# A change to a kernel

A Trainium2 kernel in raw Bass. Each change is traced through the code before it is run; then its result is given, and at the end why.

## The inputs

The reference program's inputs, by name, type and shape:

~~~text
x: float32 [50000, 160]
src: int32 [50000]
dst: int32 [50000]
edge_attr_10: float32 [50000, 10]
edge_attr_4: float32 [50000, 4]
edge_attr_8: float32 [50000, 8]
node_vec1: float32 [50000, 1]
L0_gnn_W1_s: float32 [64, 64]
L0_gnn_W1_v: float32 [32, 32]
L0_gnn_fc_w1: float32 [8, 64]
L0_gnn_fc_b1: float32 [64]
L0_gnn_fc_w2: float32 [64, 192]
L0_gnn_fc_b2: float32 [192]
L0_gnn_W2_s: float32 [96, 96]
L0_gnn_W2_v: float32 [96, 32]
L0_gnn_Wsc_s: float32 [64, 96]
L0_gnn_Wsc_v: float32 [32, 32]
L1_gnn_W_si0: float32 [64, 64]
L1_gnn_W_si1: float32 [32, 32]
L1_gnn_W_l1_0: float32 [64, 64]
L1_gnn_W_l1_1: float32 [32, 32]
L1_gnn_W_l2_00: float32 [64, 64]
L1_gnn_W_l2_10: float32 [32, 64]
L1_gnn_W_l2_01: float32 [64, 32]
L1_gnn_W_l2_11: float32 [32, 32]
L1_gnn_W_fc1: float32 [10, 100]
L1_gnn_W_fc2: float32 [100, 192]
~~~

## The kernel

This version passes the check below. Parts that the changes do not touch are left out, as marked.

~~~python
from contextlib import ExitStack
import numpy as np
import concourse.bass as bass
from concourse import mybir
F32 = mybir.dt.float32
I32 = mybir.dt.int32
BF16 = mybir.dt.bfloat16
ALU = mybir.AluOpType
ACT = mybir.ActivationFunctionType
AX = mybir.AxisListType
N = 50000
E = 50000
P = 128
MUL0, MUL1 = 64, 32
VEC = 3 * MUL1
D = MUL0 + VEC
SW = MUL0 + MUL1
BLOCKS = 4 * SW // P
WN = 2 * MUL0 + 2 * MUL1
W_SV, W_VV, W_SS, W_VS = 0, MUL0, SW, SW + MUL0
NT = 100
TILES = N // NT
PAIR = 2
NB = TILES // PAIR
RING = 8
ROW = 392
EP = P * ROW
CHUNKS = EP // P
REC = 6
LISTED = 512
TC = LISTED // P
EPS = 1e-5
PARTS = 3
HALF = P // PAIR
PARTS_X = 3
XW = PARTS_X * HALF
HE = PARTS_X * P
HN = PARTS_X * NT
AHEAD, BEHIND = 3, 9
# ... lines 40 to 45 stand in the diff
    def freed(self, depth):
        return self.n if self.serial else self.n - depth + 1
    def freed_m(self, depth):
        return self.m if self.serial else self.m - depth + 1
def main_turn(b):
    if not 0 <= b < NB:
        return None
    return Turn(b, b, b // RING, b % RING, b % 2, PAIR, False)
def run_steps(step, begin=0):
    for s in range(begin, NB + BEHIND + 1):
        step(lambda k: main_turn(s - k))
def out_cols(outw):
    def col(feature):
        return 0 if feature < SW else outw + (feature // SW - 1) * MUL1
    return [(col(k * P), col((k + 1) * P - 1) + MUL1) for k in range(BLOCKS)]
def hold(eng, sem, count):
    if isinstance(count, int) and count <= 0:
        return
    eng.wait_ge(sem, count)
def wait_apart(eng, sem, count, passed):
    if isinstance(count, int) and count <= 0:
        return
    eng.wait_ge(sem, count)
    eng.sem_inc(passed, 1)
def build(nc, x, node_a, node_col, edge_rec, dst_rows, dst_next, row_last, ee, wts, out):
    xmid = nc.dram_tensor("xmid", [N, D], F32, kind="Internal").ap()
    sources = nc.dram_tensor("sources", [2, N, D], F32, kind="Internal").ap()
    long_tab = nc.dram_tensor("long_tab", [LISTED, 4], I32, kind="Internal").ap()
    nf = ee[0].shape[0]
    ee_parts = nc.dram_tensor("ee_parts", [PARTS * nf, EP], BF16, kind="Internal").ap()
    long_num = nc.dram_tensor("long_num", [1, 1], I32, kind="Internal").ap()
    with ExitStack() as ctx:
        def sb(name, shape, dt=F32):
            return ctx.enter_context(nc.sbuf_tensor(name, shape, dt))
        def ps(name, shape, dt=F32):
            return ctx.enter_context(nc.psum_tensor(name, shape, dt))
        def sem(name):
            return ctx.enter_context(nc.semaphore(name))
# ... lines 84 to 87 left out
        w = {name: sb("w_" + name, list(ap.shape)) for name, ap in wts.items()}
        fc1_parts = sb("fc1_parts", [PARTS * PARTS * nf + PARTS, wts["fc1_0"].shape[1]], BF16)
        one_rows = sb("one_rows", [P, P], BF16)
        b2_parts = sb("b2_parts", [P, WN], BF16)
        S1 = RING + 1
        win = sb("win", [P, S1, PAIR, REC], I32)
        starts = sb("starts", [TC, P], I32)
        tile_i = sb("tile_i", [P, TC], I32)
        bound = sb("bound", [P, 2 * TC])
        full = sb("full", [P, 2 * TC])
        low = sb("low", [P, 2 * TC])
        steps = sb("steps", [P, CHUNKS])
# ... lines 100 to 102 left out
        s_list = sem("s_list")
# ... lines 104 to 107 left out
        ee_sb = sb("ee_sb", [SW, S1, PAIR, 2 * P], BF16)
        xg = sb("xg", [P, S1, PAIR, XW])
        xn = sb("xn", [P, S1, PAIR, XW])
        xo = sb("xo", [P, S1, PAIR, XW])
# ... lines 112 to 123 left out
        ev = sb("ev", [P, S1, PAIR, 2, D])
        he = sb("he", [P, 2, PARTS_X, PAIR, HALF])
        hn = sb("hn", [P, 2, PARTS_X, PAIR, HALF])
        she = sb("she", [P, S1, PAIR, 4])
        hT = sb("hT", [P, S1, HE + HN])
        hid = sb("hid", [P, 2, PAIR, P])
        xw_sb = sb("xw_sb", [P, 2, PAIR, D + WN])
        pw = sb("pw", [P, PAIR, MUL0])
        qv = sb("qv", [P, PAIR, 3, MUL1])
        tv = sb("tv", [P, 2, PAIR, MUL1])
        msg = sb("msg", [P, 2, PAIR, 4, SW])
        base = sb("base", [P, 1])
        base_i = sb("base_i", [P, 1], I32)
        dst_f = sb("dst_f", [P, 1])
        sel = sb("sel", [P, 2, PAIR, NT])
        aggT = sb("aggT", [P, 2, PAIR, BLOCKS, NT])
        fe = sb("fe", [P, 2, PAIR, 2 * SW])
        a_sb = sb("a_sb", [NT, TILES])
        long_a = sb("long_a", [NT, 1])
        hT_ps = ps("hT_ps", [P, PAIR, 512])
        xw_ps = ps("xw_ps", [P, PAIR, 512])
        agg_ps = ps("agg_ps", [P, PAIR, 512])
# ... lines 146 to 151 stand in the diff
    w, wts = v["w"], v["wts"]
    ident, iota_n, neghalf, zeros = v["ident"], v["iota_n"], v["neghalf"], v["zeros"]
    xn, xg, ee_sb, b2_parts, one_rows = v["xn"], v["xg"], v["ee_sb"], v["b2_parts"], v["one_rows"]
    dst_rows, dst_next, row_last = v["dst_rows"], v["dst_next"], v["row_last"]
    ee, ee_parts, fc1_parts = v["ee"], v["ee_parts"], v["fc1_parts"]
    long_tab, starts, agg_ps = v["long_tab"], v["starts"], v["agg_ps"]
    nf = ee[0].shape[0]
    e_buf = v["ev"][:, :, :, :, :].rearrange("p s j k c -> p (s j k c)")[:, 0:nf * ROW].rearrange("p (f r) -> p f r", r=ROW)
    e_parts = (v["hT"][:, :, :].rearrange("p s c -> p (s c)")[:, 0:PARTS * nf * ROW // 2].bitcast(BF16)
               .rearrange("p (g r) -> p g r", r=ROW))
    tile_i, bound, full, low, steps, ones, upper = (v[k] for k in ("tile_i", "bound", "full", "low", "steps", "ones", "upper"))
    iv = sb("iv", [P, 4 * P], I32)
    step_i = sb("step_i", [P, CHUNKS], I32)
    last_i = sb("last_i", [P, P], I32)
    d_i = sb("d_i", [P, 2, ROW], I32)
    scr = sb("scr", [P, 2, ROW])
    full_i = sb("full_i", [P, 2 * TC], I32)
    found_i = sb("found_i", [P, 2 * TC, ROW], I32)
    part = sb("part", [P, 2 * TC])
    bad = sb("bad", [P, 1])
    ok = v["ok"]
    dflt = sb("dflt", [1, 4], I32)
    w_parts = sb("w_parts", [nf + 1, PARTS, wts["fc1_0"].shape[1]], BF16)
    b_parts = sb("b_parts", [1, PARTS, WN], BF16)
    s_last = sem("s_last")
    s_order = sem("s_order")
    s_ee = sem("s_ee")
    s_cast = sem("s_cast")
    s_rest = sem("s_rest")
    s_parts = sem("s_parts")
    s_wparts = sem("s_wparts")
    s_stack = sem("s_stack")
    s_iota = sem("s_iota")
    s_ones = sem("s_ones")
    s_w = sem("s_w")
    s_vec = v["s_vec"]
    s_full = sem("s_full")
    s_found = [sem(f"s_found{k}") for k in range(2)]
    s_to_pe, s_from_pe = v["s_to_pe"], v["s_from_pe"]
    s_list = v["s_list"]
    nw = len(w)
    count = v["links"]
    eh = [slice(0, nf // 2), slice(nf // 2, nf)]
    with nc.Block() as block:
        @block.sync
        def _(sp):
            sp.dma_start(last_i[:, :], row_last.partition_broadcast(P)).then_inc(s_last, 16)
            sp.dma_start(e_buf[:, :, :], ee[0].rearrange("f (p r) -> p f r", p=P)).then_inc(s_ee, 16)
            sp.dma_start(d_i[:, 0, :], dst_rows).then_inc(s_order, 16)
            sp.dma_start(d_i[:, 1, :], dst_next).then_inc(s_order, 16)
            for name in w:
                sp.dma_start(w[name][:, :], wts[name]).then_inc(s_w, 16)
            sp.dma_start(v["a_sb"][:, :], v["node_a"]).then_inc(s_w, 16)
            sp.wait_ge(s_iota, 5)
            sp.dma_start(long_tab[0:1, :], dflt[:, :]).then_inc(s_list, 16)
            for g in range(PARTS):
                sp.wait_ge(s_cast, 2 * (g + 1))
                sp.dma_start(ee_parts[g * nf:(g + 1) * nf, :].rearrange("f (p r) -> p f r", p=P), e_parts[:, g * nf:(g + 1) * nf, :]).then_inc(s_parts, 16)
            sp.wait_ge(s_list, 16)
            sp.wait_ge(s_parts, 16 * PARTS)
            sp.wait_ge(s_stack, 16 * (PARTS * PARTS + PARTS + PARTS * PAIR))
        @block.scalar
        def _(act):
            act.wait_ge(s_ones, 1)
            act.copy(ee_sb[:, :, :, :].rearrange("p s j (h e) -> p (s j h) e", h=2),
                     one_rows[0:SW, :].unsqueeze(1).to_broadcast([SW, 2 * PAIR * (RING + 1), P]))
            act.wait_ge(s_ee, 16)
            for g in range(PARTS):
                for k in range(2):
                    hold(act, s_rest, 2 * (g - 1) + k + 1)
                    act.copy(e_parts[:, g * nf + k * nf // 2:g * nf + (k + 1) * nf // 2, :], e_buf[:, eh[k], :]).then_inc(s_cast, 1)
            act.wait_ge(s_wparts, 1)
            for g in range(PARTS):
                for i in range(PARTS):
                    at = (g * PARTS + i) * nf
                    act.dma_start(fc1_parts[at:at + nf, :], w_parts[0:nf, g, :]).then_inc(s_stack, 16)
                at = PARTS * PARTS * nf + g
                act.dma_start(fc1_parts[at:at + 1, :], w_parts[nf:nf + 1, g, :]).then_inc(s_stack, 16)
                for j in range(PAIR):
                    act.dma_start(b2_parts[j * HALF + g:j * HALF + g + 1, :], b_parts[:, g, :]).then_inc(s_stack, 16)
        @block.gpsimd
        def _(pool):
            pool.iota(tile_i[:, :], pattern=[[P, TC]], base=0, channel_multiplier=1).then_inc(s_iota, 1)
            pool.memset(one_rows[:, :], 1.0).then_inc(s_ones, 1)
            pool.iota(iv[:, 0:P], pattern=[[1, P]], base=0, channel_multiplier=-1).then_inc(s_iota, 1)
            pool.iota(iv[:, P:P + PAIR * NT], pattern=[[1, PAIR * NT]], base=0, channel_multiplier=0).then_inc(s_iota, 1)
            pool.iota(step_i[:, :], pattern=[[P, CHUNKS]], base=0, channel_multiplier=0).then_inc(s_iota, 1)
            pool.memset(neghalf[:, :], -0.5)
            pool.memset(zeros[:, :], 0.0)
            pool.memset(dflt[:, 0:2], 0)
            pool.memset(dflt[:, 2:3], 1)
            pool.memset(dflt[:, 3:4], 0).then_inc(s_iota, 1)
            pool.memset(xn[:, :, :, D:XW], 0.0)
            pool.memset(xg[:, :, :, D:XW], 0.0)
            pool.memset(v["mv"][:, :, :, :, :], 0.0)
            pool.wait_ge(s_full, 1)
            for k in range(2 * TC):
                pool.indirect_dma_start(out=found_i[:, k, :], out_offset=None, in_=dst_rows,
                                        in_offset=bass.IndirectOffsetOnAxis(ap=full_i[:, k:k + 1], axis=0)).then_inc(s_found[k // TC], 16)
        @block.vector
        def _(dve):
            def link(ins):
                count[0] += 1
                ins.then_inc(s_vec, 1)
                dve.wait_ge(s_vec, count[0])
            def remainder(g):
                for k in range(2):
                    dve.wait_ge(s_cast, 2 * g + k + 1)
                    dve.tensor_tensor(e_buf[:, eh[k], :], e_buf[:, eh[k], :], e_parts[:, g * nf + k * nf // 2:g * nf + (k + 1) * nf // 2, :],
                                      ALU.subtract).then_inc(s_rest, 1)
            dve.wait_ge(s_iota, 1)
            dve.tensor_scalar(bound[:, 0:TC], tile_i[:, :], float(NT), None, ALU.mult)
            link(dve.tensor_scalar(bound[:, TC:2 * TC], tile_i[:, :], float(NT), float(NT), ALU.mult, ALU.add))
            dve.wait_ge(s_last, 16)
            for k in range(2 * TC):
# ... lines 267 to 270 left out
            dve.wait_ge(s_iota, 4)
# ... lines 272 to 307 left out
            for k in range(2 * TC):
                dve.wait_ge(s_found[k // TC], 16 * TC)
                link(dve.tensor_scalar(scr[:, k % 2, :], found_i[:, k, :], bound[:, k:k + 1], 0.0, ALU.is_lt, ALU.add,
                                       accum_out=part[:, k:k + 1]))
            link(dve.scalar_tensor_tensor(out=low[:, :], in0=full[:, :], scalar=float(ROW), in1=part[:, :],
# ... lines 313 to 315 left out
            dve.tensor_scalar(low[:, :], low[:, :], ok[:, 0:1], None, ALU.mult).then_inc(s_to_pe, 1)
            dve.wait_ge(s_from_pe, 2)
            dve.tensor_copy(starts[:, :], agg_ps[0:TC, 1, 0:P])
        @block.tensor
        def _(pe):
            pe.wait_ge(s_to_pe, 1)
            pe.matmul(agg_ps[:, 0, 0:1], ones[:, :], bad[:, :], start=True, stop=True).then_inc(s_from_pe, 1)
            pe.wait_ge(s_to_pe, 2)
            pe.transpose(agg_ps[0:TC, 1, 0:P], low[:, 0:TC], ident[:, :]).then_inc(s_from_pe, 1)
class LongTiles:
    def __init__(self, nc, sb, sem, v):
        self.agg_ps, self.long_tab, self.long_num = v["agg_ps"], v["long_tab"], v["long_num"]
        self.tile_i, self.bound, self.low, self.steps, self.ones, self.upper, self.ok = (
            v[k] for k in ("tile_i", "bound", "low", "steps", "ones", "upper", "ok"))
        self.scr = sb("scr_long", [P, CHUNKS])
        self.num = sb("num", [P, TC])
        self.chunks = sb("chunks", [P, TC])
        self.flag = sb("flag", [P, TC])
        self.pos = sb("pos", [P, TC])
        self.run = sb("run", [P, TC + 1])
        self.rec = sb("rec", [P, TC, 4])
        self.rec_i = sb("rec_i", [P, TC, 4], I32)
        self.pos_i = sb("pos_i", [P, TC], I32)
        self.tot_i = sb("tot_i", [P, 1], I32)
        self.s_list = v["s_list"]
# ... lines 341 to 346 stand in the diff
            count[0] += 1
            ins.then_inc(self.s_vec, 1)
            dve.wait_ge(self.s_vec, count[0])
        low, num, chunks, flag, pos, run, rec, bound, ok = self.low, self.num, self.chunks, self.flag, self.pos, self.run, self.rec, self.bound, self.ok
        link(dve.tensor_tensor(num[:, :], low[:, TC:2 * TC], low[:, 0:TC], ALU.subtract))
        for k in range(TC):
            link(dve.tensor_scalar(self.scr[:, :], self.steps[:, :], num[:, k:k + 1], 0.0, ALU.is_lt, ALU.add,
                                   accum_out=chunks[:, k:k + 1]))
        link(dve.tensor_scalar(chunks[:, :], chunks[:, :], -float(CHUNKS), ok[:, 0:1], ALU.add, ALU.mult))
        link(dve.tensor_scalar(chunks[:, :], chunks[:, :], float(CHUNKS), None, ALU.add))
        link(dve.tensor_scalar(flag[:, :], chunks[:, :], 1.5, None, ALU.is_gt))
        link(dve.tensor_scalar(pos[:, :], bound[:, 0:TC], float(N) - 0.5, None, ALU.is_lt))
        dve.tensor_tensor(flag[:, :], flag[:, :], pos[:, :], ALU.mult).then_inc(self.s_to_pe, 1)
        dve.wait_ge(self.s_from_pe, 3)
        link(dve.memset(run[:, 0:1], 0.0))
        for k in range(TC):
            link(dve.tensor_tensor(run[:, k + 1:k + 2], run[:, k:k + 1], self.agg_ps[:, 1, P + k:P + k + 1], ALU.add))
        link(dve.tensor_tensor(pos[:, :], run[:, 0:TC], self.agg_ps[:, 1, 0:TC], ALU.add))
        link(dve.tensor_scalar(pos[:, :], pos[:, :], -2.0 * LISTED, None, ALU.add))
        link(dve.tensor_tensor(pos[:, :], pos[:, :], flag[:, :], ALU.mult))
        link(dve.tensor_scalar(pos[:, :], pos[:, :], 2.0 * LISTED, None, ALU.add))
        dve.tensor_copy(self.pos_i[:, :], pos[:, :])
        link(dve.tensor_scalar(run[:, TC:TC + 1], run[:, TC:TC + 1], 1.0, None, ALU.max))
        dve.tensor_copy(self.tot_i[:, :], run[:, TC:TC + 1])
        dve.tensor_copy(rec[:, :, 0], self.tile_i[:, :])
        dve.tensor_copy(rec[:, :, 1], low[:, 0:TC])
        dve.tensor_copy(rec[:, :, 2], chunks[:, :])
        link(dve.tensor_copy(rec[:, :, 3], bound[:, 0:TC]))
        dve.tensor_copy(self.rec_i[:, :, :], rec[:, :, :]).then_inc(self.s_rec, 1)
    def tensor(self, pe):
        pe.wait_ge(self.s_to_pe, 3)
        pe.matmul(self.agg_ps[:, 1, 0:TC], self.upper[:, :], self.flag[:, :], start=True, stop=True)
        pe.matmul(self.agg_ps[:, 1, P:P + TC], self.ones[:, :], self.flag[:, :], start=True, stop=True).then_inc(self.s_from_pe, 1)
    def sync(self, sp):
        sp.wait_ge(self.s_rec, 1)
        sp.dma_start(self.long_num, self.tot_i[0:1, :]).then_inc(self.s_list, 16)
    def gpsimd(self, pool, k):
        if k == 0:
            pool.wait_ge(self.s_rec, 1)
# ... lines 386 to 394 stand in the diff
    ident, iota_n, neghalf, zeros = v["ident"], v["iota_n"], v["neghalf"], v["zeros"]
    win, starts, ee_sb, xg, xn, xo = v["win"], v["starts"], v["ee_sb"], v["xg"], v["xn"], v["xo"]
    st, mv, ve, rs, nmr, he, hn, she = v["st"], v["mv"], v["ve"], v["rs"], v["nmr"], v["he"], v["hn"], v["she"]
    hT, hid, xw_sb, pw, qv, tv, msg = v["hT"], v["hid"], v["xw_sb"], v["pw"], v["qv"], v["tv"], v["msg"]
    base, base_i, sel, aggT, fe = v["base"], v["base_i"], v["sel"], v["aggT"], v["fe"]
    st2, mv2, ve2, rs2, nmr2, h2, hT2, ev = (v[k] for k in ("st2", "mv2", "ve2", "rs2", "nmr2", "h2", "hT2", "ev"))
    hT_ps, xw_ps, agg_ps, out_ps = v["hT_ps"], v["xw_ps"], v["agg_ps"], v["out_ps"]
    sources, a_sb, long_a, node_col = v["sources"], v["a_sb"], v["long_a"], v["node_col"]
    xw = D + WN
    pre_ps = hT_ps[:, :, 0:2 * D].rearrange("p j (k c) -> p j k c", k=2)
    near_ps, far_ps, hT2_ps = hT_ps[:, 0, 0:HE + NT], hT_ps[:, 1, 0:2 * NT], hT_ps[:, 1, 2 * NT:2 * NT + HN]
    if first:
        hid_ps = out_ps[:, 0, 2 * SW:2 * SW + P]
        w_ps = xw_ps[:, :, 0:xw]
    else:
        hid_ps = xw_ps[:, 1, 0:PAIR * P].rearrange("p (j e) -> p j e", j=PAIR)
        w_ps = xw_ps[:, 0, 0:PAIR * WN].rearrange("p (j c) -> p j c", j=PAIR)
    sums_ps = [agg_ps, agg_ps if first else hT_ps]
    rows_ps = [out_ps] if first else [out_ps[:, h, 0:PAIR * D].rearrange("p (j c) -> p j c", j=PAIR) for h in range(2)]
    deep = 1 if first else 2
    edge_rec, long_tab, long_num, ee = v["edge_rec"], v["long_tab"], v["long_num"], v["ee_parts"] if layer == 0 else v["ee"][1]
    nrow = ee.shape[0]
    krad = PARTS * nrow + PARTS if first else SW
    ee_all = ee_sb[:, :, :, 0:P] if first else ee_sb[:, :, :, :].bitcast(F32)
    fc1 = v["fc1_parts"] if first else w["fc1_"]
    hidden = 64 if first else 100
    one_rows, b2_parts = v["one_rows"], v["b2_parts"]
    S1 = RING + 1
    long_tiles = v["long_tiles"]
    outw = SW if first else MUL0
    def sem(name):
# ... lines 426 to 432 stand in the diff
    raw_stats = sem_first("raw_stats")
    mv_ready = sem_first("mv_ready")
    ve_ready = sem_first("ve_ready")
    rs_ready = sem_first("rs_ready")
    he_ready = sem_first("he_ready")
    nmr_ready = sem_first("nmr_ready")
    raw_stats2 = sem_first("raw_stats2")
    mv2_ready = sem_first("mv2_ready")
    ve2_ready = sem_first("ve2_ready")
    rs2_ready = sem_first("rs2_ready")
    nmr2_ready = sem_first("nmr2_ready")
    h2_ready = sem_first("h2_ready")
    hT2_done = sem_first("hT2_done")
    hT2_copied = sem_first("hT2_copied")
    pre_done = sem_first("pre_done")
    ev_ready = sem_first("ev_ready")
    she_ready = sem_first("she_ready")
    hn_ready = sem_first("hn_ready")
    xo_ready = sem_first("xo_ready")
    hT_done = sem_first("hT_done")
# ... lines 453 to 465 left out
    sel_ready = sem("sel_ready")
    agg_done = sem("agg_done")
    agg_closed = sem("agg_closed")
    aggT_copied = sem("aggT_copied")
    out_done = sem("out_done")
    gates_ready = sem_first("gates_ready")
    gated_ready = sem_first("gated_ready")
    rows_ready = sem("rows_ready")
    base_added = None if first else sem("base_added")
    base_in = sem("base_in")
    passed = sem("passed")
    per_store = 48 if first else 16
    def node_attr(t, j):
        return long_a[:, 0:1] if t.serial else a_sb[:, t.n * PAIR + j:t.n * PAIR + j + 1]
    def harmonics(t):
        return she[:, t.slot, 0:t.tiles, :] if first else win[:, t.slot, 0:t.tiles, 2:REC].bitcast(F32)
    def rows_of(dram, t):
        return dram[bass.ds(t.n * (PAIR * NT), PAIR * NT), :].rearrange("(j p) c -> p j c", p=NT)
    def in_parts(row):
        return row.rearrange("p (c m) -> p c m", c=PARTS_X)
    def wait_hT(eng, done, t, behind):
        eng.wait_ge(done, t.n + 1 if t.serial else min(t.n + behind + 1, NB))
# ... lines 488 to 497 stand in the diff
                chunk(Turn(before + NB, f + NB, before, RING, 0, 1, True), record, j)
# ... lines 499 to 504 stand in the diff
            def load_tile(t, j, start):
                sp.dma_start(win[:, t.slot, j, :], edge_rec[bass.ds(start, P), :]).then_inc(win_in[t.slot], 16)
                rows = ee[:, bass.ds(start, P)]
                if first:
                    rows = rows.unsqueeze(0).to_broadcast([PARTS, nrow, P])
                sp.dma_start(ee_all[0:PARTS * nrow if first else nrow, t.slot, j, :], rows).then_inc(win_in[t.slot], 16)
            cols = new_dram.shape[1]
            def load_waits(t):
                hold(sp, sel_ready, t.freed(RING))
                if first:
                    hold(sp, she_ready, t.freed(RING))
                    hold(sp, xo_ready, t.freed(RING))
                else:
                    hold(sp, msg_ready, t.freed(RING))
                hold(sp, hid_done, t.freed(RING))
            def step(T):
# ... lines 521 to 526 stand in the diff
                        sp.load(regs, starts[k:k + 1, c:c + RING * PAIR])
                    first_edge = [sp.snap(regs[t.slot * PAIR + j], min_val=0, max_val=EP - P) for j in range(PAIR)]
                    load_waits(t)
                    for j in range(PAIR):
                        load_tile(t, j, first_edge[j])
                    if first:
                        sp.dma_start(xn[0:NT, t.slot, :, 0:D], rows_of(node_rows, t)).then_inc(xn_in[t.slot], 16)
                if (t := T(0)) and not first:
# ... lines 535 to 555 stand in the diff
                    sp.dma_start(ev[0:NT, RING, 0, 0, :], node_rows[bass.ds(tile * NT, NT), :]).then_inc(xn_in[RING], 16)
                    sp.dma_start(ev[0:NT, RING, 0, 1, :], sources[1, bass.ds(tile * NT, NT), :]).then_inc(xn_in[RING], 16)
                return tile, start
            def chunk(t, record, j):
                tile, start = record
                sp.wait_ge(agg_done, t.n)
                load_waits(t)
                load_tile(t, 0, sp.snap(edge, min_val=0, max_val=EP - P))
                sp.reg_add(edge, edge, P)
# ... lines 565 to 570 stand in the diff
                    for k in range(2):
# ... lines 572 to 577 stand in the diff
                wait_apart(pool, win_in[t.slot], (t.uses + 1) * (32 * t.tiles), passed)
                wait_apart(pool, he_ready if first else msg_ready, t.freed(RING), passed)
                for j in range(t.tiles):
                    pool.indirect_dma_start(out=xg[:, t.slot, j, 0:D], out_offset=None, in_=edge_rows,
                                            in_offset=bass.IndirectOffsetOnAxis(ap=win[:, t.slot, j, 0:1], axis=0)
                                            ).then_inc(xg_in[t.slot], 16)
            def rstd(t):
                b = t.tiles
                hold(pool, hn_ready, t.freed(2))
                hold(pool, she_ready, t.freed(2))
                wait_apart(pool, mv_ready, t.n + 1, passed)
                pool.tensor_scalar(ve[:, :, 0:b], mv[:, t.half, :, 0:b, 1], EPS, None, ALU.add).then_inc(ve_ready, 1)
                pool.wait_ge(ve_ready, t.n + 1)
                pool.tensor_tensor(rs[:, t.half, :, 0:b], ve[:, :, 0:b],
                                   neghalf[:, 0:2 * b].rearrange("p (a b) -> p a b", a=2), ALU.pow).then_inc(rs_ready, 1)
            def rstd2(t):
                b = t.tiles
                hold(pool, h2_ready, t.freed_m(2))
                hold(pool, nmr2_ready, t.freed_m(2))
                wait_apart(pool, mv2_ready, t.m + 1, passed)
                pool.tensor_scalar(ve2[:, 0:b], mv2[:, t.half, 0:b, 1], EPS, None, ALU.add).then_inc(ve2_ready, 1)
                pool.wait_ge(ve2_ready, t.m + 1)
                pool.tensor_tensor(rs2[:, t.half, 0:b], ve2[:, 0:b], neghalf[0:NT, 0:b], ALU.pow).then_inc(rs2_ready, 1)
            def step(T):
                if t := T(-1):
                    gather(t)
                if (u := T(LIST_AT)) and first and u.n < TC:
                    long_tiles.gpsimd(pool, u.n)
# ... lines 606 to 609 left out
            run_steps(step, -1)
# ... lines 611 to 619 left out
        def _(dve):
            def stats(t):
# ... lines 622 to 624 left out
                for k, (rows, r) in enumerate(((xg, P), (xn, NT))):
                    for j in range(b):
                        ins = dve.bn_stats(st[0:r, t.half, k, j, :], rows[0:r, t.slot, j, 0:D])
# ... lines 628 to 636 left out
            def edge_h(t):
# ... lines 638 to 641 left out
                mean = mv[:, t.half, 0, 0:b, 0:1].unsqueeze(1).to_broadcast([P, PARTS_X, b, HALF])
                dve.tensor_tensor(he[:, t.half, :, 0:b, :], xg[:, t.slot, 0:b, :].rearrange(parts, c=PARTS_X), mean,
                                  ALU.subtract).then_inc(he_ready, 1)
            def residual(t):
                b = t.tiles
                if not t.serial:
                    hold(dve, stored[t.slot], t.uses * per_store)
                dve.wait_ge(hn_ready, t.n + 1)
                parts = "p j (c m) -> p j c m"
                dve.tensor_tensor(xo[0:NT, t.slot, 0:b, :].rearrange(parts, c=PARTS_X), xn[0:NT, t.slot, 0:b, :].rearrange(parts, c=PARTS_X),
                                  hn[0:NT, t.half, :, 0:b, :].rearrange("p c j m -> p j c m"), ALU.add).then_inc(xo_ready, 1)
            def add_base(t):
                b = t.tiles
                dve.wait_ge(xn_in[t.slot], (t.m - (NB - 1)) * 32 if t.serial else (t.uses + 1) * 32)
                if not t.serial:
                    hold(dve, stored[t.slot], t.uses * per_store)
                dve.tensor_tensor(xo[0:NT, t.slot, 0:b, 0:D], ev[0:NT, t.slot, 0:b, 0, :], ev[0:NT, t.slot, 0:b, 1, :],
                                  ALU.add).then_inc(base_added, 1)
            def scales(t):
# ... lines 661 to 666 left out
                hold(dve, scaled_ready, t.freed(RING))
                dve.tensor_tensor(she[:, t.slot, 0:b, :], win[:, t.slot, 0:b, 2:REC].bitcast(F32), r.unsqueeze(2).to_broadcast([P, b, 4]),
                                  ALU.mult).then_inc(she_ready, 1)
            def one_hot(t):
                b = t.tiles
                dve.wait_ge(win_in[t.slot], (t.uses + 1) * (32 * b))
                hold(dve, agg_done, t.freed(2))
                if t.serial:
                    dve.wait_ge(base_set, t.m - (NB - 1))
                    dve.tensor_copy(dst_f[:, :], win[:, t.slot, 0, 1:2]).then_inc(dst_ready, 1)
                    dve.wait_ge(dst_ready, t.uses + 1)
                    ins = dve.tensor_scalar(sel[:, t.half, 0, :], iota_n[:, 0, :], dst_f[:, 0:1], base[:, 0:1], ALU.subtract, ALU.is_equal)
                else:
                    rows = win[:, t.slot, 0:b, 1:2].to_broadcast([P, b, NT])
                    ins = dve.scalar_tensor_tensor(out=sel[:, t.half, 0:b, :], in0=iota_n[:, 0:b, :], scalar=float(t.n * PAIR * NT), in1=rows,
                                                   op0=ALU.add, op1=ALU.is_equal)
                ins.then_inc(sel_ready, 1)
            def operands(t):
                b = t.tiles
                xs = xw_sb[:, t.half, 0:b, 0:D] if first else xg[:, t.slot, 0:b, 0:D]
                x_s = xs[:, :, 0:MUL0]
                x_v = xs[:, :, MUL0:D].rearrange("p j (c m) -> p j c m", c=3)
                wt = xw_sb[:, t.half, 0:b, D:D + WN]
                e1 = harmonics(t)[:, :, 1:4].unsqueeze(3)
                return b, x_s, x_v, wt, e1
            def products(t):
# ... lines 693 to 696 left out
                else:
                    dve.wait_ge(xg_in[t.slot], (t.uses + 1) * (16 * b))
                    dve.wait_ge(win_in[t.slot], (t.uses + 1) * (32 * b))
# ... lines 700 to 703 left out
                dve.tensor_tensor(msg[:, t.half, 0:b, 1:4, 0:MUL0], pw[:, 0:b, :].unsqueeze(2).to_broadcast([P, b, 3, MUL0]),
# ... lines 705 to 707 left out
            def messages(t):
# ... lines 709 to 713 left out
                dve.tensor_tensor(msg[:, t.half, 0:b, 1:4, MUL0:SW], x_v,
                                  wt[:, :, W_VS:WN].unsqueeze(2).to_broadcast([P, b, 3, MUL1]), ALU.mult)
# ... lines 716 to 718 left out
            def gated_vectors(t):
# ... lines 720 to 723 left out
                dve.tensor_tensor(g[:, :, SW:2 * SW].rearrange("p j (c m) -> p j c m", c=3),
                                  o[:, :, SW:2 * SW].rearrange("p j (c m) -> p j c m", c=3),
                                  g[:, :, 0:MUL1].unsqueeze(2).to_broadcast([NT, b, 3, MUL1]), ALU.mult).then_inc(gated_ready, 1)
            def new_rows(t):
                b = t.tiles
                if first:
# ... lines 730 to 732 left out
                    dve.tensor_tensor(xo[0:NT, t.slot, 0:b, 0:D], xo[0:NT, t.slot, 0:b, 0:D], g[:, :, MUL1:2 * SW],
                                      ALU.add).then_inc(rows_ready, 1)
                else:
                    dve.wait_ge(out_done, t.m + 1)
                    dve.wait_ge(base_added, t.m + 1)
                    for j in range(b):
                        ins = dve.scalar_tensor_tensor(out=xo[0:NT, t.slot, j, 0:D], in0=rows_ps[t.half][0:NT, j, :],
                                                       scalar=node_attr(t, j), in1=xo[0:NT, t.slot, j, 0:D],
                                                       op0=ALU.mult, op1=ALU.add)
                    ins.then_inc(rows_ready, 1)
            def stats2(t):
                dve.wait_ge(rows_ready, t.m + 1)
                for j in range(t.tiles):
                    ins = dve.bn_stats(st2[:, j, :], xo[0:NT, t.slot, j, 0:D])
# ... lines 747 to 760 left out
            def step(T):
# ... lines 762 to 788 left out
            if first:
                long_tiles.vector(dve)
            run_steps(step)
            def load(f):
                dve.wait_ge(base_in, f * 32 + 32)
                dve.tensor_scalar(base[:, 0:1], base_i[:, :], -1.0, None, ALU.mult).then_inc(base_set, 1)
# ... lines 795 to 816 left out
            second_pass(dve, load, chunk, finish)
        @block.scalar
        def _(act):
# ... lines 820 to 835 left out
            def copy_hT(t):
                b = t.tiles
                act.wait_ge(hT_done, t.n + 1)
                hold(act, out_done, t.freed_m(RING))
                hold(act, xw_done, t.freed(RING))
                act.activation(hT[:, t.slot, 0:HE + NT], near_ps, ACT.Relu)
                act.copy(hT[:, t.slot, HE + NT:HE + HN], far_ps).then_inc(hT_copied, 1)
            def copy_xw(t):
# ... lines 844 to 846 left out
                if first:
                    act.copy(xw_sb[:, t.half, 0:b, 0:D + W_SS], xw_ps[:, 0:b, 0:D + W_SS]).then_inc(xw_copied, 1)
                    act.wait_ge(she_ready, t.n + 1)
                else:
                    act.copy(xw_sb[:, t.half, 0:b, D:D + W_SS], w_ps[:, 0:b, 0:W_SS]).then_inc(xw_copied, 1)
                    act.wait_ge(win_in[t.slot], (t.uses + 1) * (32 * b))
                for j in range(b):
                    ins = act.activation(xw_sb[:, t.half, j, D + W_SS:D + WN], w_ps[:, j, xw - SW:xw] if first else w_ps[:, j, W_SS:WN],
                                         ACT.Copy, scale=harmonics(t)[:, j, 0:1])
                ins.then_inc(scaled_ready, 1)
            def copy_agg(t):
                b = t.tiles
                if t.serial:
                    act.wait_ge(agg_closed, t.m - (NB - 1))
# ... lines 861 to 873 left out
            def store(t):
                act.wait_ge(rows_ready, t.m + 1)
                act.dma_start(rows_of(new_dram, t), xo[0:NT, t.slot, :, 0:D]).then_inc(stored[t.slot], 16)
            def node_h2(t):
                act.wait_ge(nmr2_ready, t.m + 1)
                hold(act, hT2_done, t.freed_m(1))
                for j in range(t.tiles):
                    ins = act.activation(h2[:, :, j, :], in_parts(xo[0:NT, t.slot, j, :]), ACT.Relu, bias=nmr2[:, t.half, j:j + 1],
                                         scale=rs2[:, t.half, j:j + 1])
                ins.then_inc(h2_ready, 1)
            def copy_hT2(t):
                b = t.tiles
                act.wait_ge(hT2_done, t.m + 1)
                wait_hT(act, hT_done, t, PRE - 2)
                hold(act, pre_done, t.freed_m(1))
                act.copy(hT2[:, :], hT2_ps).then_inc(hT2_copied, 1)
            def scale_pre(t):
                act.wait_ge(pre_done, t.m + 1)
                for j in range(t.tiles):
                    ins = act.activation(ev[0:NT, t.slot, j, :, :], pre_ps[0:NT, j, :, :], ACT.Copy, scale=node_attr(t, j))
                ins.then_inc(ev_ready, 1)
            def step(T):
                if (t := T(PRE)) and first:
                    copy_hT2(t)
                if (t := T(2)) and first:
                    copy_hT(t)
                if t := T(4):
                    copy_agg(t)
                if (t := T(7)) and first:
                    node_h2(t)
                if (t := T(1)) and first:
                    node_h(t)
                if (t := T(PRE)) and first:
                    scale_pre(t)
                if t := T(5):
                    gates(t)
                if t := T(2):
# ... lines 911 to 916 stand in the diff
            def chunk(t, record, j):
                hidden_act(t)
                if first:
                    node_h(t)
                    copy_hT(t)
                copy_xw(t)
            def finish(t, record, f):
                copy_agg(t)
                gates(t)
                if first:
                    node_h2(t)
                    copy_hT2(t)
                    act.wait_ge(base_in, f * 32 + 32)
                    scale_pre(t)
            second_pass(act, lambda f: None, chunk, finish)
        @block.tensor
        def _(pe):
            def pair_cols(rows):
                return rows.rearrange("p j m -> p (j m)")
            def tile_rows(j):
# ... lines 937 to 939 left out
            def transposes(t):
                hold(pe, hT_copied, t.freed(1))
                hold(pe, ev_ready, t.m if t.serial else t.n - (PRE - 1) + 1)
# ... lines 943 to 950 left out
            def radial(t):
                pe.wait_ge(win_in[t.slot], (t.uses + 1) * (32 * t.tiles))
# ... lines 953 to 955 left out
                for j in range(t.tiles):
                    if first:
                        ins = pe.matmul(hid_ps, fc1[:, j * HALF:j * HALF + P], ee_all[0:krad, t.slot, j, :], start=j == 0, stop=j == t.tiles - 1)
                    else:
                        ins = pe.matmul(hid_ps[0:fc1.shape[1], j, :], fc1[:, :], ee_all[0:krad, t.slot, j, :], start=True, stop=True)
                ins.then_inc(hid_done, 1)
            def edges(t):
# ... lines 963 to 966 left out
                if first:
                    for c in range(PARTS_X):
                        c0, c1 = c * MUL0, min((c + 1) * MUL0, D)
# ... lines 970 to 972 left out
                    for j in range(t.tiles):
                        r = tile_rows(j)
                        pe.matmul(w_ps[:, j, D:D + WN], one_rows[r, :], b2_parts[r, :], start=True, stop=False)
                for j in range(t.tiles):
                    if first:
                        r = tile_rows(j)
                        ins = pe.matmul(w_ps[:, j, D:D + WN], hid[r, t.half, 0, :], w["fc2_"][r, :], start=False, stop=True)
# ... lines 980 to 982 left out
            def sums(t):
                flat = msg[:, :, :, :, :].rearrange("p h j c m -> p h j (c m)")
                pe.wait_ge(msg_ready, t.n + 1)
                pe.wait_ge(sel_ready, t.n + 1)
# ... lines 987 to 993 left out
            def outputs(t):
                pe.wait_ge(aggT_copied, t.m + 1)
                hold(pe, rows_ready, t.freed_m(deep))
                if first:
                    pe.wait_ge(hid_ready, t.n + 1 if t.serial else min(t.n + BESIDE, NB))
                rows = rows_ps[0 if first else t.half]
                for j in range(t.tiles):
                    for k, (c0, c1) in enumerate(out_cols(outw)):
                        fresh = k == 0 and (first or j == 0)
                        ins = pe.matmul(rows[0:NT, j, c0:c1], aggT[:, t.half, j, k, :], w[f"out{k}_"][:, :],
# ... lines 1004 to 1012 left out
            def transposes2(t):
                pe.wait_ge(h2_ready, t.m + 1)
                hold(pe, hT2_copied, t.freed_m(1))
                hold(pe, ev_ready, t.m)
                wait_hT(pe, hT_copied, t, PRE - 3)
# ... lines 1018 to 1020 left out
            def pre(t):
                pe.wait_ge(hT2_copied, t.m + 1)
                wait_hT(pe, hT_copied, t, PRE - 2)
                for c in range(PARTS_X):
                    c0, c1 = c * MUL0, min((c + 1) * MUL0, D)
# ... lines 1026 to 1031 left out
            def step(T):
# ... lines 1033 to 1036 left out
                if (t := T(PRE)) and first:
# ... lines 1038 to 1046 left out
            if first:
                long_tiles.tensor(pe)
            run_steps(step)
            def load(f):
                pe.wait_ge(aggT_copied, f + NB)
                pe.matmul(agg_ps[:, 0, 0:BLOCKS * NT], zeros[:, 0:P], zeros[:, 0:BLOCKS * NT], start=True, stop=False, skip_group_check=True)
# ... lines 1053 to 1065 left out
            second_pass(pe, load, chunk, finish)
def kernel(**inputs):
# ... lines 1068 to 1073 left out
    xa = np.zeros((N, D), np.float32)
# ... lines 1075 to 1077 left out
    arrays["node_a"] = a["node_vec1"].reshape(TILES, NT).T
    arrays["node_col"] = a["node_vec1"]
    edge_rec = np.zeros((EP, REC), np.int32)
    edge_rec[:, 1] = N
    edge_rec[:E, 0] = a["src"]
    edge_rec[:E, 1] = a["dst"]
    edge_rec[:E, 2:] = a["edge_attr_4"].view(np.int32)
    arrays["edge_rec"] = edge_rec
    dst = np.full((EP + 1,), N, np.int32)
    dst[:E] = a["dst"]
    arrays["dst_rows"] = dst[:EP].reshape(P, ROW)
    arrays["dst_next"] = dst[1:].reshape(P, ROW)
    arrays["row_last"] = dst[:EP].reshape(P, ROW)[:, ROW - 1]
    for layer, name in enumerate(("edge_attr_8", "edge_attr_10")):
        t = np.zeros((a[name].shape[1], EP), np.float32)
        t[:, :E] = a[name].T
        arrays[f"ee{layer}"] = t
# ... lines 1095 to 1098 left out
    def out_blocks(layer, scalars, vectors):
        outw = scalars.shape[1]
# ... lines 1101 to 1104 left out
        return {f"out{k}_{layer}": t[k * P:(k + 1) * P, c0:c1] for k, (c0, c1) in enumerate(out_cols(outw))}
# ... lines 1106 to 1108 left out
    def below(m):
        t = np.zeros((SW, m.shape[1]), np.float32)
        t[:m.shape[0]] = m
# ... lines 1112 to 1132 left out
    ap = {k[3:]: nc.dram_tensor(k, v.shape, mybir.dt.from_np(v.dtype), kind="ExternalInput").ap() for k, v in arrays.items()}
    out = nc.dram_tensor("out", (N, D), F32, kind="ExternalOutput").ap()
    build(nc, ap["x"], ap["node_a"], ap["node_col"], ap["edge_rec"], ap["dst_rows"], ap["dst_next"], ap["row_last"], [ap["ee0"], ap["ee1"]],
# ... lines 1136 to 1138 left out
    res = np.zeros((N, D), np.float32)
# ... lines 1140 to 1142 left out
~~~

## The check

Each version is built for the chip and then run in the instruction-level simulator with its race detector on. The run must end, and the outputs must be finite and agree with the reference within bounds. A version can fail by a data race, a semaphore race, a deadlock, NaN or inf, wrong values, a read of memory that it has not written, or a refusal by the build. The simulator fills memory that was never written with NaN and refuses most reads of bytes that still belong to an earlier tile.

## Change 1, to the kernel above

~~~diff
--- before.py
+++ after.py
@@ -40,6 +40,7 @@
 PRE = 8
 BESIDE = 4
 LIST_AT = 40
+LAST = 6
 class Turn:
     def __init__(self, n, m, uses, slot, half, tiles, serial):
         self.n, self.m, self.uses, self.slot, self.half, self.tiles, self.serial = n, m, uses, slot, half, tiles, serial
@@ -146,6 +147,7 @@
         out_ps = ps("out_ps", [P, PAIR, 512])
         setup(nc, ctx, sb, sem, dict(locals()))
         long_tiles = LongTiles(nc, sb, sem, dict(locals()))
+        win_sems = [[sem(f"win_in{k}_{layer}") for k in range(S1)] for layer in range(2)]
         for layer, (node_rows, edge_rows, new_dram) in enumerate([(x, x, xmid), (xmid, sources[0], out)]):
             one_layer(nc, ctx, layer, node_rows, edge_rows, new_dram, dict(locals()))
 def setup(nc, ctx, sb, sem, v):
@@ -341,6 +343,8 @@
         self.s_vec, self.links, self.s_to_pe, self.s_from_pe = v["s_vec"], v["links"], v["s_to_pe"], v["s_from_pe"]
         self.s_rec = sem("s_rec")
         self.s_scat = sem("s_scat")
+        self.s_table = sem("s_table")
+        self.table = v["ev"][P - 1:P].rearrange("p s j k c -> p (s j k c)")[:, 0:4 * LISTED + 1].bitcast(I32)
     def vector(self, dve):
         count = self.links
         def link(ins):
@@ -386,9 +390,16 @@
         pool.indirect_dma_start(out=self.long_tab, out_offset=bass.IndirectOffsetOnAxis(ap=self.pos_i[:, k:k + 1], axis=0),
                                 in_=self.rec_i[:, k, :], in_offset=None,
                                 bounds_check=LISTED - 1, oob_is_err=False).then_inc(self.s_scat, 16)
-    def listed(self, eng):
-        eng.wait_ge(self.s_list, 32)
-        eng.wait_ge(self.s_scat, 16 * TC)
+    def copy_list(self, sp):
+        sp.wait_ge(self.s_list, 32)
+        sp.wait_ge(self.s_scat, 16 * TC)
+        sp.dma_start(self.table[:, 0:4 * LISTED], self.long_tab.rearrange("a b -> (a b)").unsqueeze(0)).then_inc(self.s_table, 16)
+        sp.dma_start(self.table[:, 4 * LISTED:4 * LISTED + 1], self.long_num).then_inc(self.s_table, 16)
+    def count(self, eng):
+        eng.wait_ge(self.s_table, 32)
+        return eng.value_load(self.table[:, 4 * LISTED:4 * LISTED + 1], min_val=1, max_val=TILES)
+    def field(self, eng, f, k, low, high):
+        return eng.value_load(self.table[:, bass.ds(f * 4 + k, 1)], min_val=low, max_val=high)
 def one_layer(nc, ctx, layer, node_rows, edge_rows, new_dram, v):
     first = layer == 0
     w = {k[:-1]: t for k, t in v["w"].items() if k.endswith(str(layer))}
@@ -426,7 +437,7 @@
         return ctx.enter_context(nc.semaphore(f"{name}{layer}"))
     def sem_first(name):
         return sem(name) if first else None
-    win_in = [sem(f"win_in{k}_") for k in range(S1)]
+    win_in = v["win_sems"][layer]
     xn_in = [sem(f"xn_in{k}_") for k in range(S1)]
     xg_in = [sem(f"xg_in{k}_") for k in range(S1)]
     stored = [sem(f"stored{k}_") for k in range(S1)]
@@ -488,10 +499,9 @@
     def second_pass(eng, load, chunk, finish):
         q = eng.alloc_register(f"chunks_before{layer}")
         eng.reg_mov(q, 0)
-        long_tiles.listed(eng)
-        n_long = eng.value_load(long_num, min_val=1, max_val=TILES)
+        n_long = long_tiles.count(eng)
         with eng.Fori(0, n_long) as f:
-            n_chunks = eng.value_load(long_tab[bass.ds(f, 1), 2:3], min_val=1, max_val=CHUNKS)
+            n_chunks = long_tiles.field(eng, f, 2, 1, CHUNKS)
             record = load(f)
             with eng.Fori(0, n_chunks) as j:
                 before = eng.snap(q, min_val=0, max_val=TILES * CHUNKS)
@@ -499,6 +509,11 @@
                 eng.reg_add(q, q, 1)
             done = eng.snap(q, min_val=1, max_val=TILES * CHUNKS)
             finish(Turn(done + (NB - 1), f + NB, done - 1, RING, 0, 1, True), record, f)
+    def store_rows(eng, t):
+        eng.wait_ge(ev_ready, t.m + 1)
+        eng.dma_start(rows_of(new_dram, t), xo[0:NT, t.slot, :, 0:D]).then_inc(stored[t.slot], 16)
+        for k in range(2):
+            eng.dma_start(rows_of(sources[k], t), ev[0:NT, t.slot, :, k, :]).then_inc(stored[t.slot], 16)
     with nc.Block() as block:
         @block.sync
         def _(sp):
@@ -521,6 +536,8 @@
                 t = T(-AHEAD)
                 if (u := T(LIST_AT)) and first and u.n == 0:
                     long_tiles.sync(sp)
+                if (u := T(LIST_AT)) and first and u.n == LIST_AT:
+                    long_tiles.copy_list(sp)
                 if t:
                     if t.slot == 0:
                         k, c = divmod(t.n * PAIR, P)
@@ -535,21 +552,17 @@
                     hold(sp, base_added, t.freed_m(RING))
                     sp.dma_start(ev[0:NT, t.slot, :, 0, :], rows_of(node_rows, t)).then_inc(xn_in[t.slot], 16)
                     sp.dma_start(ev[0:NT, t.slot, :, 1, :], rows_of(sources[1], t)).then_inc(xn_in[t.slot], 16)
-                if (t := T(PRE + 1)) and first:
-                    sp.wait_ge(ev_ready, t.m + 1)
-                    sp.dma_start(rows_of(new_dram, t), xo[0:NT, t.slot, :, 0:D]).then_inc(stored[t.slot], 16)
-                    for k in range(2):
-                        sp.dma_start(rows_of(sources[k], t), ev[0:NT, t.slot, :, k, :]).then_inc(stored[t.slot], 16)
+                if (t := T(PRE + 1)) and first and t.n < NB - LAST:
+                    store_rows(sp, t)
             regs = [sp.alloc_register(f"first_edge{layer}_{k}") for k in range(RING * PAIR)]
-            run_steps(step, -AHEAD)
-            for k in range(RING):
-                sp.wait_ge(stored[k], per_store * len(range(k, NB, RING)))
+            if not first:
+                sp.load(regs, starts[0:1, 0:RING * PAIR])
+            run_steps(step, -AHEAD if first else 0)
             edge = sp.alloc_register(f"edge{layer}")
             def load(f):
-                tile = sp.value_load(long_tab[bass.ds(f, 1), 0:1], min_val=0, max_val=TILES - 1)
-                start = sp.value_load(long_tab[bass.ds(f, 1), 1:2], min_val=0, max_val=EP - P)
+                tile = long_tiles.field(sp, f, 0, 0, TILES - 1)
+                start = long_tiles.field(sp, f, 1, 0, EP - P)
                 sp.reg_mov(edge, start)
-                sp.wait_ge(sel_ready, NB)
                 sp.dma_start(base_i[:, :], long_tab[bass.ds(f, 1), 3:4].partition_broadcast(P)).then_inc(base_in, 16)
                 sp.dma_start(long_a[:, :], node_col[bass.ds(tile * NT, NT), :]).then_inc(base_in, 16)
                 if not first:
@@ -565,6 +578,8 @@
                 if first:
                     sp.dma_start(xn[0:NT, t.slot, 0, 0:D], node_rows[bass.ds(tile * NT, NT), :]).then_inc(xn_in[t.slot], 16)
             def finish(t, record, f):
+                for k in range(RING):
+                    sp.wait_ge(stored[k], per_store * len(range(k, NB, RING)))
                 sp.wait_ge(ev_ready if first else rows_ready, t.m + 1)
                 sp.dma_start(new_dram[bass.ds(record[0] * NT, NT), :], xo[0:NT, t.slot, 0, 0:cols]).then_inc(stored[RING], 16)
                 if first:
@@ -572,6 +587,13 @@
                         sp.dma_start(sources[k, bass.ds(record[0] * NT, NT), :], ev[0:NT, t.slot, 0, k, :]).then_inc(stored[RING], 16)
                 wait_apart(sp, stored[RING], f * per_store + per_store, passed)
             second_pass(sp, load, chunk, finish)
+            if first:
+                sp.load(regs, starts[0:1, 0:RING * PAIR])
+                for n in range(AHEAD):
+                    for j in range(PAIR):
+                        edge = sp.snap(regs[n * PAIR + j], min_val=0, max_val=EP - P)
+                        sp.dma_start(win[:, n, j, :], edge_rec[bass.ds(edge, P), :]).then_inc(v["win_sems"][1][n], 16)
+                        sp.dma_start(ee_sb[:, :, :, :].bitcast(F32)[0:v["ee"][1].shape[0], n, j, :], v["ee"][1][:, bass.ds(edge, P)]).then_inc(v["win_sems"][1][n], 16)
         @block.gpsimd
         def _(pool):
             def gather(t):
@@ -911,6 +933,8 @@
                     copy_xw(t)
                 if t := T(1):
                     hidden_act(t)
+                if (t := T(PRE)) and first and t.n >= NB - LAST:
+                    store_rows(act, t)
                 if (t := T(6)) and not first:
                     store(t)
             run_steps(step)
~~~

### Trace

1. The hunks, in the diff's order.
- `LAST = 6` is a constant.
- `win_sems` creates the 9 `win_in` semaphores of both layers in `build`.
- `s_table` and `table` are added. `table` is an I32 view of `ev` on partition 127, 2049 words.
- `listed` becomes `copy_list`, `count` and `field`.
- `win_in` is taken from `win_sems`.
- `second_pass` reads the SBUF table instead of DRAM.
- `store_rows` is factored out. SP issues it for n < 244, ACT for n = 244..249.
- SP calls `copy_list` at one step.
- SP's layer 1 starts at step 0 with its own `sp.load`.
- The `stored` waits move into `finish`, and `sel_ready` leaves `load`.
- SP preloads layer 1's `win` and `ee_sb` slots 0..2 at the end of layer 0.

2. Table space and owner. `ev` holds 9*2*2*160 = 5760 words per partition, so 2049 fit with no new allocation. Does anything else write partition 127? `scale_pre` writes `ev[0:NT, ...]` and SP's loads write `ev[0:NT, ...]`, which is partitions 0..99. `e_buf` covers all 128, but only inside `setup`'s Block, whose SP waits for `s_parts`. No printed line writes those bytes during the layers.

3. When is the table written? `u.n == LIST_AT` with `u = T(40)` gives s = 80. `long_tiles.sync` ran at s = 40 and Pool's scatters at s = 40..43. `s_list` reaches 16 (default row) + 16 (`long_num`) = 32, and `s_scat` reaches 16*4 = 64. Pool's steps 40..43 need SP's loads only up to about n = 44, issued earlier, so the wait at s = 80 closes no cycle. Two DMAs then bring `s_table` to 32, the value that `count` requires on every engine before its first load.

4. What does the copy read? `self.long_tab.rearrange(...)` is all 512 rows. Written rows are row 0 by `dflt` and the listed rows by the scatter; unlisted positions become 1024 and are dropped by `bounds_check=LISTED - 1`. Most rows are therefore copied without ever being written. Are those words consumed? `field` reads `f * 4 + k` with f < `n_long`, and positions are a dense running count, so only written rows reach a register. When nothing is listed, `n_long` is 1 and row 0 holds the default. The copy moves I32 to I32, so no float operand is formed from the filler. Whether the simulator objects to moving such words by DMA is not settled by the printed lines; this remains a risk of G.

5. Index bounds: f is at most 499, so `f * 4 + 2` is at most 1998 of 2049. The count sits at word 2048, outside the rows. The DMA `base_i` from `long_tab` is still issued by SP, which itself waited in `copy_list`.

6. Removed `sel_ready` wait in `load`. `load` writes `base_i`, `long_a` and, in layer 1, `ev` slot RING. In the main pass `node_attr` uses `a_sb`, and `base` is read only by serial `one_hot`; main slots are 0..7. For f ≥ 1, `finish` of f-1 waited for `ev_ready` or `rows_ready`, which follow the readers. `chunk` still has `sp.wait_ge(agg_done, t.n)` with t.n ≥ 250. Nothing is left open here.

7. Moved `stored` waits. Does `finish` always run? `n_long` is at least 1 by `ALU.max` with 1.0, so f = 0 runs. The waits precede the write of `new_dram` and `sources` rows, which is the access that overlaps main stores in DRAM. All layer-0 stores are also waited for before the Block ends, ACT's six included, since the counts cover `range(k, NB, RING)`.

8. ACT stores. n = 244 has slot 4, uses 30. Two engines increment `stored[4]`: SP for n = 4..236, ACT for 244. `residual(244)` holds `stored[4]` at 30*48 = 1440, so every SP store of that slot has landed before `xo` is rewritten, and `ev_ready` 245 comes later still. No wait can mix the two. The last trip, n = 249, is at s = 257, within 259. In `step` the store stands after `scale_pre` of the same t, so the wait on ACT's own `ev_ready` is met when that instruction completes. The DVE writes of `xo` are ordered through `rows_ready`, `nmr2_ready` and `node_h2`.

9. Preload. For n = 0..2, two tiles and two DMAs each give 4*16 = 64 on `win_sems[1][n]`, equal to `(0 + 1) * (32 * 2)`. Are the layer-0 readers of slots 0..2 finished? SP passed `load_waits` with serial t.n ≥ 250: `sel_ready`, `she_ready`, `xo_ready` and `hid_done` cover `one_hot`, `scales`, the gather (its `xg_in` precedes statistics and hence `she`) and `radial`. Serial chunks touch slot 8 only.

10. The ee view: `ee_sb` bitcast to F32 is `[96, 9, 2, 128]`, and the rows written are `v["ee"][1].shape[0]`, exactly as `load_tile` does in layer 1. Rows above keep their old bytes, as for slots 3..7.

11. Layer 1 start. At s = 0, T(-3) gives n = 3; n = 0..2 are preloaded. Registers load inside `step` only when the slot is 0, first at n = 8, so the new `sp.load(regs, starts[0:1, 0:16])` serves n = 3..7. Other actions in SP's `step` use T(0) or later, so steps -3..-1 lose nothing else. The refill n = 8 holds `sel_ready`, `msg_ready` and `hid_done` at 1 in layer 1.

12. The name `edge` is rebound after `second_pass` has already traced `load` and `chunk`, so the closures used the register. Semaphore values survive Blocks: `s_list` counts 16 in `setup` and 32 in layer 0. The preload DMAs may be in flight over the Block's end, but every layer-1 reader waits on `win_in`.

13. Semaphore total grows by one. A register load from SBUF already exists for `starts`; a register-held offset there is new, and the Trainium skill does not say it is illegal.

14. Weighing: orders and counts close. The riskiest new access is `copy_list`, with its unwritten rows; consumption is closed by f < `n_long`. Next is the preload, closed by `load_waits`. The forecast is a pass, with G the main alternative.

Verdict before the run: it passes the check (chance of passing: 69 in 100).

### Result

The version read memory that it had not written, or went out of bounds.

~~~text
RuntimeError: Attempt to read data for DRAM tensor long_tab accessed memory that's partially uninitialized
~~~

## Trying a fix

Step 4 found this: `copy_list` reads all 512 rows of `long_tab`, while `dflt` fills only row 0 and the scatters fill listed rows. This repair writes every row before the scatters. Widening `dflt`'s DMA does so under the existing `s_list` wait, leaving the copy unchanged.

~~~diff
--- before.py
+++ after.py
@@ -206,5 +206,5 @@
             sp.dma_start(v["a_sb"][:, :], v["node_a"]).then_inc(s_w, 16)
             sp.wait_ge(s_iota, 5)
-            sp.dma_start(long_tab[0:1, :], dflt[:, :]).then_inc(s_list, 16)
+            sp.dma_start(long_tab.unsqueeze(0), dflt[:, :].unsqueeze(1).to_broadcast([1, LISTED, 4])).then_inc(s_list, 16)
             for g in range(PARTS):
                 sp.wait_ge(s_cast, 2 * (g + 1))
~~~

One DMA now writes all 512 rows with the default record, and `setup` still waits for `s_list` at 16 before the layers scatter into them, so the copy reads only written words. The count stays at 32. The new risks are whether the DMA accepts the repeated SBUF source, and a later fault in the preload or ACT stores that the early stop hid; the trace's orders there recount well, so a pass is likely. Chance of passing: 80 in 100.

The patched version passed the check.

The run confirms that a default record in all 512 rows, written before the scatters, cures the read the checker refused; the patched version was not run on a chip. The copy, the preload and the ACT stores all stand, so nothing of the change is given up and no wait is added. `setup` only stores a larger default. The pass covers the hunks together and proves none of them alone.

## Why change 1 failed

The rule that decides the case is the check's own: a version fails by a read of memory that it has not written, and the message shows that a DMA's source counts as such a read. Before the change each load named `long_tab[bass.ds(f, 1), ...]` with f below `n_long`, and those rows are written. On a chip the code shows no harm: the filler words go into `table`, and `field` uses only `f * 4 + k` with f below `n_long`. Not run.

The trace in hindsight. Step 4 had the fault in hand, but it asked whether the words were consumed and left the copy itself unsettled. Step 14 named the copy the riskiest access, yet forecast a pass because consumption is "closed by f < `n_long`". That bound governs later register loads; the DMA source is the access that is judged. The forecast leaned, without support, on a plain I32 copy escaping the rule.

Printed lines sufficed: 512 rows in `LISTED`, 500 in `TILES`, one default row, and dropped positions. Step 4's "Most rows" is unproved, since the number of listed tiles depends on the data; at least 12 rows are certain.

Step 3 ordered the copy after the writers correctly, but ordering is not coverage.

To carry over. When a change replaces reads of selected rows of a DRAM table by one bulk copy, check that earlier writes cover every byte the copy names, whatever is later used; in this case the simulator refused the copy itself.
